# A change to a kernel

A Trainium2 kernel in raw Bass. Each change is traced through the code before it is run; then its result is given, and at the end why.

## The inputs

The reference program's inputs, by name, type and shape:

~~~text
L0_attn_hidden_states: float32 [8, 512, 128]
L0_attn_Wq: float32 [128, 128]
L0_attn_bq: float32 [128]
L0_attn_Wk: float32 [128, 128]
L0_attn_bk: float32 [128]
L0_attn_Wv: float32 [128, 128]
L0_attn_bv: float32 [128]
L0_attn_Wo: float32 [384, 128]
L0_attn_bo: float32 [128]
L0_attn_Wg: float32 [128, 3]
L0_attn_bg: float32 [3]
L0_attn_Wc: float32 [512, 128]
L0_attn_bc: float32 [128]
L0_attn_Ws: float32 [128, 1]
L0_attn_bs: float32 [1]
L0_ffn_Wq: float32 [1024, 128]
L0_ffn_keys: float32 [8, 32, 2, 64]
L0_ffn_W_down: float32 [8192, 128]
L0_ffn_W_up: float32 [8192, 128]
~~~

## The kernel

This version passes the check below. Parts that the changes do not touch are left out, as marked.

~~~python
from contextlib import ExitStack
import concourse.bass as bass
from concourse import mybir
from concourse.alu_op_type import AluOpType as ALU
F32 = mybir.dt.float32
BF16 = mybir.dt.bfloat16
ACT = mybir.ActivationFunctionType
AX_X = mybir.AxisListType.X
P = 128
RATIO = 4
SELECT_K = 64
WINDOW = 32
# ... lines 13 to 15 left out
HEADS = 8
# ... lines 17 to 21 left out
PAIRS = [(5, 0), (6, 0), (7, 0), (0, 7), (0, 6), (0, 5), (0, 4), (0, 3), (0, 2), (0, 1), (2, 0),
# ... lines 23 to 26 left out
CANDS = len(PAIRS)
THIRDS = CANDS - 1 - 2 * SLOTS
TWO = 2 * CANDS
# ... lines 30 to 49 left out
OUT_SCALE = 256 * 1e5
# ... lines 51 to 54 left out
def program(nc, x, wq, bq, wk, bk, wv, bv, wo, bo, wg, bg, wc, bc, ws, bs,
            ffn_wq, ffn_keys, ffn_down, ffn_up, out):
    B, L, D = x.shape
    assert D == P and L % P == 0 and B % 2 == 0
    TB = L // P
    TILES = B * TB
    BLOCKS = L // RATIO
    WPT = P // WINDOW
# ... lines 63 to 68 stand in the diff
    ctx = ExitStack()
    with ctx:
        def sb(name, shape, dt=F32):
            return ctx.enter_context(nc.sbuf_tensor(name, shape, dt))
        def bank(name):
            return ctx.enter_context(nc.psum_tensor(name, [P, 512], F32))
        def sem(name):
            return ctx.enter_context(nc.semaphore(name))
        sim_bank = [bank(f"sim{i}") for i in range(2)]
        scratch = [bank(f"scratch{i}") for i in range(2)]
        s_bank = bank("s_bank")
        out_bank = s_bank
        c_bank = bank("c_bank")
        f_bank = bank("f_bank")
# ... lines 83 to 88 stand in the diff
        neg_half = sb("neg_half", [P, TILES])
        win_mask = sb("win_mask", [P, TB, WKEYS], BF16)
        ident16 = sb("ident16", [P, P], BF16)
        wq_sb, wk_sb, wv_sb = (sb(n, [P, D]) for n in ("wq_sb", "wk_sb", "wv_sb"))
        wc_sb = sb("wc_sb", [P, RATIO, D])
        wo_sb = sb("wo_sb", [P, 3, D])
        bq_sb, bqs_sb, bk_sb, bv_sb, bc_sb = (sb(n, [P, 1]) for n in ("bq_sb", "bqs_sb", "bk_sb", "bv_sb", "bc_sb"))
# ... lines 96 to 108 left out
        order = sb("order", [P, HEADS, CANDS], BF16)
        zw_sb = sb("zw_sb", [P, 4])
        zw_rows = sb("zw_rows", [P, B, 4, B])
        up_sb = sb("up_sb", [TWO, D])
        x_sb = sb("x_sb", [P, TILES, D])
# ... lines 114 to 118 left out
        geluT = sb("geluT", [TWO, TILES * P])
# ... lines 120 to 139 left out
        qcs, kcs, vcs = (sb(n, [P, CS]) for n in ("qcs", "kcs", "vcs"))
# ... lines 141 to 148 left out
        pT_win = sb("pT_win", [WKEYS + 1, TB, P])
        pT_cs = sb("pT_cs", [P, 2, P])
        spare = sb("spare", [P, 2, TB, D])
        sum2, nmean2, sq2, var2, rstd2, nmr2 = (
            sb(n, [P, TB]) for n in ("sum2", "nmean2", "sq2", "var2", "rstd2", "nmr2"))
        s_norm = [sb(f"s_norm{i}", [P, TB, D]) for i in range(2)]
# ... lines 155 to 157 left out
        gap = [sb(f"gap{i}", [P, HEADS, CANDS]) for i in range(4)]
        slot_gap = sb("slot_gap", [P, HEADS, SLOTS])
        last8 = [sb(f"last8_{i}", [P, HEADS, 8]) for i in range(2)]
        past = sb("past", [P, HEADS, CANDS])
        side = sb("side", [P, HEADS, CANDS], BF16)
        key = [sb(f"key{i}", [P, HEADS, CANDS], BF16) for i in range(2)]
        slot_key = sb("slot_key", [P, HEADS, SLOTS], BF16)
        key8 = sb("key8", [P, HEADS, 8], BF16)
        over = sb("over", [P, HEADS, CANDS], BF16)
        out_by = sb("out_by", [P, HEADS, CANDS])
        drop = sb("drop", [P, HEADS, CANDS])
        den = [sb(f"den{i}", [P, HEADS]) for i in range(2)]
# ... lines 170 to 175 stand in the diff
        tanh1_f = sb("tanh1_f", [P, TB, D])
        half_f = sb("half_f", [P, TB, D])
        y1 = sb("y1", [P, TB, D])
        y3 = sb("y3", [P, TB, D])
        y_sb = sb("y_sb", [P, TB, D])
        x_in = [sem(f"x_in{i}") for i in range(4)]
        keys_in, fwq_in, zw_in, down_in, w_late = (
            sem(n) for n in ("keys_in", "fwq_in", "zw_in", "down_in", "w_late"))
        FWQ_DMAS, ZW_DMAS, DOWN_DMAS, LATE_DMAS = 2, 2 + 4, 2, 9 + TB + 1
        bqs_done = sem("bqs_done")
        consts = sem("consts")
        keysT_ready, keysT_out, fold_ready, sim_w_done, expert_of_done, experts_ready, experts_in = (
            sem(n) for n in ("keysT_ready", "keysT_out", "fold_ready", "sim_w_done", "expert_of_done", "experts_ready",
                             "experts_in"))
        gaps_step, gaps_of_done = sem("gaps_step"), sem("gaps_of_done")
        stats1, mean1, norm1_ready, xn_done = (
            sem("stats1"), sem("mean1"), sem("norm1_ready"), [sem("xn_done_even"), sem("xn_done_odd")])
        pool_step = sem("pool_step")
        xt_full, xt_out, side_full, side_out = (sem(n) for n in ("xt_full", "xt_out", "side_full", "side_out"))
        zw_done, z_ready, z_done, gate_ready = (sem(n) for n in ("zw_done", "z_ready", "z_done", "gate_ready"))
        unit_full, unit_out = sem("unit_full"), sem("unit_out")
        sim_ready, sim_top8, sim_used, top_done = sem("sim_ready"), sem("sim_top8"), sem("sim_used"), sem("top_done")
        topT_ready, topT_out, gap_ready, gap_out = (sem(n) for n in ("topT_ready", "topT_out", "gap_ready", "gap_out"))
        slot_gap_done, last8_done, past_done, side_done = (
            sem(n) for n in ("slot_gap_done", "last8_done", "past_done", "side_done"))
        key_done, slot_key_done, key8_done, over_done = (
            sem(n) for n in ("key_done", "slot_key_done", "key8_done", "over_done"))
# ... lines 203 to 208 stand in the diff
        away_done = sem("away_done")
        gate_exp, gate_step, gate_sig, gate_inv = (sem(n) for n in ("gate_exp", "gate_step", "gate_sig", "gate_inv"))
        s_ready, max_done, p_exp, rinv_done, rgate_done, p_scaled = (
            sem(n) for n in ("s_ready", "max_done", "p_exp", "rinv_done", "rgate_done", "p_scaled"))
        out_ready, sums2, mean2, squares2, norm2_step, norm2_ready, s_done = (
            sem(n) for n in ("out_ready", "sums2", "mean2", "squares2", "norm2_step", "norm2_ready", "s_done"))
        y_step, y_free, y_done, y_stored = sem("y_step"), sem("y_free"), sem("y_done"), sem("y_stored")
# ... lines 216 to 220 left out
        M_UNITS = 12
        (U_QW, U_KW, U_VW, U_COMP, U_SEL, U_SELT, U_QK, U_V,
         U_VWW, U_VWC, U_PTW, U_PTC) = range(M_UNITS)
        def m_unit(b, k):
            return M_UNITS * b + k
# ... lines 226 to 232 stand in the diff
        @block.sync
        def _(sp):
            for i, (b0, b1) in enumerate(X_PARTS):
                sp.dma_start(x_sb[:, TB * b0:TB * b1, :], x_v[:, TB * b0:TB * b1, :]).then_inc(x_in[i], 16)
            sp.dma_start(zw_sb[:, 0:1], ws[:, :]).then_inc(zw_in, 16)
            sp.dma_start(zw_sb[:, 1:4], wg[:, :]).then_inc(zw_in, 16)
            for k, src in enumerate([bs[0:1], bg[0:1], bg[1:2], bg[2:3]]):
                sp.dma_start(bz_sb[k * B:(k + 1) * B, :],
                             src.rearrange("(a n) -> a n", a=1).to_broadcast([B, 1])).then_inc(zw_in, 16)
            for dst, src in ((down_sb, ffn_down), (wup_sb, ffn_up)):
                sp.dma_start(dst[:, :, :], src[0:2 * P, :].rearrange("(k p) d -> p k d", p=P)).then_inc(down_in, 16)
            for dst, src in ((wq_sb, wq), (wk_sb, wk), (wv_sb, wv)):
                sp.dma_start(dst[:, :], src[:, :]).then_inc(w_late, 16)
            for dst, src in ((bq_sb, bq), (bk_sb, bk), (bv_sb, bv), (bc_sb, bc)):
                sp.dma_start(dst[:, :], src.rearrange("(n a) -> n a", a=1)).then_inc(w_late, 16)
            sp.dma_start(wc_sb[:, :, :], wc.rearrange("(r p) n -> p r n", p=P)).then_inc(w_late, 16)
            sp.dma_start(wo_sb[:, :, :], wo.rearrange("(r p) n -> p r n", p=P)).then_inc(w_late, 16)
            for j in range(TB):
                sp.dma_start(vww[WKEYS:WKEYS + 1, j, :], bo.rearrange("(a n) -> a n", a=1)).then_inc(w_late, 16)
            sp.wait_ge(consts, CONSTS)
            sp.dma_start(pT_win[WKEYS:WKEYS + 1, :, :], ones_row[:, :].rearrange("a (t p) -> a t p", t=TB)
                         ).then_inc(w_late, 16)
            def store_y(b):
# ... lines 256 to 266 stand in the diff
            def step(ins):
                steps[0] += 1
                ins.then_inc(consts, 1)
                pool.wait_ge(consts, steps[0])
            nc.gpsimd.memset(zw_rows[:, :, :, :], 0.0)
# ... lines 272 to 310 left out
            def past_of(n):
                pool.wait_ge(last8_done, n + 1)
                if n >= 1:
                    pool.wait_ge(side_done, n)
                nc.gpsimd.tensor_tensor(past[:, :, :], gap[n % 4][:, :, :],
                                        last8[n % 2][:, :, 7:8].to_broadcast([P, HEADS, CANDS]),
                                        ALU.subtract).then_inc(past_done, 1)
            def keys_of(n):
                pool.wait_ge(side_done, n + 1)
# ... lines 320 to 322 left out
                nc.gpsimd.tensor_tensor(key[n % 2][:, :, :], side[:, :, :], order[:, :, :],
                                        ALU.add).then_inc(key_done, 1)
            def over_of(n):
                pool.wait_ge(key8_done, n + 1)
                if n >= 1:
                    pool.wait_ge(out_by_done, n)
                nc.gpsimd.tensor_tensor(over[:, :, :], key[n % 2][:, :, :],
                                        key8[:, :, 7:8].to_broadcast([P, HEADS, CANDS]),
# ... lines 331 to 337 stand in the diff
            def weigh(n):
                pool.wait_ge(rden_done, n + 1)
                if n >= 2:
                    pool.wait_ge(c_ready, n - 1)
                nc.gpsimd.tensor_tensor(wgt[n % 2][:, :, :], prob[n % 2][:, :, :],
                                        rden[n % 2][:, :].unsqueeze(2).to_broadcast([P, HEADS, CANDS]),
                                        ALU.mult).then_inc(wgt_done, 1)
            def gelu_times_weights(b):
                pool.wait_ge(c_out, b + 1)
                if b >= 1:
                    pool.wait_ge(f_ready, b)
                nc.gpsimd.tensor_tensor(actT[:, :], geluT[:, bass.ts(b, L)], c_sb[:, :],
                                        ALU.mult).then_inc(act_done, 1)
# ... lines 351 to 366 left out
            def scale_probs(b):
# ... lines 368 to 388 left out
            def gate_silu(b):
                pool.wait_ge(f_out, b + 1)
                if b >= 1:
                    pool.wait_ge(y_step, 2 * b)
                nc.gpsimd.tensor_tensor(y1[:, :, :], tanh1_f[:, :, :], half_f[:, :, :], ALU.mult).then_inc(y_step, 1)
            def gate_attention(b):
                pool.wait_ge(y_step, 2 * b + 1)
                pool.wait_ge(s_done, b + 1)
                if b >= 1:
                    pool.wait_ge(y_done, b)
                nc.gpsimd.tensor_tensor(y3[:, :, :], y1[:, :, :], s_norm[b % 2][:, :, :],
                                        ALU.mult).then_inc(y_step, 1)
            def add_input(b):
                pool.wait_ge(y_step, 2 * b + 2)
                pool.wait_ge(y_free, b + 1)
                nc.gpsimd.tensor_tensor(y_sb[:, :, :], y3[:, :, :], x_sb[:, bass.ts(b, TB), :],
                                        ALU.add).then_inc(y_done, 1)
            def turn(n):
# ... lines 407 to 427 left out
                if j == 3 and b - 2 in rows:
                    add_input(b - 2)
                if n == 2:
                    sum_gates()
# ... lines 432 to 439 stand in the diff
            for half in range(2):
                act.dma_start(fwq_sb[half * DKEY:(half + 1) * DKEY, :, :],
                              ffn_wq[bass.ts(half, HEADS * DKEY), :].rearrange("(h c) d -> c h d", h=HEADS)
                              ).then_inc(fwq_in, 16)
            def norm_rows(b):
                act.wait_ge(norm1_ready, 1 + [b0 <= b < b1 for b0, b1 in NORM_GROUPS].index(True))
                for t in range(TB * b, TB * b + TB):
                    last = nc.scalar.activation(xn_all[:, t, :], x_sb[:, t, :], ACT.Identity,
                                                bias=nmr1[:, t:t + 1], scale=rstd1[:, t:t + 1])
# ... lines 449 to 467 left out
            def take_topT(n):
                act.wait_ge(topT_ready, n + 1)
                nc.scalar.activation(topT[:, :], t_bank[:, 0:2 * P], ACT.Copy).then_inc(topT_out, 1)
            def take_gaps(n):
                act.wait_ge(gap_ready, n + 1)
                if n >= 4:
                    act.wait_ge(drop_done, n - 3)
                nc.scalar.activation(gap[n % 4][:, :, :].rearrange("p h c -> p (h c)"), t_bank[:, 0:HEADS * CANDS],
                                     ACT.Copy).then_inc(gap_out, 1)
# ... lines 477 to 483 left out
            nc.scalar.activation(up_sb[:, :], c_bank[0:TWO, 2 * P:3 * P], ACT.Copy).then_inc(experts_in, 1)
# ... lines 485 to 490 left out
            nc.scalar.activation(bqs_sb[:, :], bq_sb[:, :], ACT.Copy, scale=SCALE).then_inc(bqs_done, 1)
            act.wait_ge(bqs_done, 1)
            act.wait_ge(gate_ready, 1)
            nc.scalar.activation(gexp[:, :, :, :],
# ... lines 495 to 503 stand in the diff
                if n >= 1:
                    act.wait_ge(drop_done, n)
                nc.scalar.activation(out_by[:, :, :], over[:, :, :], ACT.Relu, scale=OUT_SCALE).then_inc(out_by_done, 1)
            def exps(n):
                d = n % 2
                act.wait_ge(drop_done, n + 1)
                if n >= 2:
                    act.wait_ge(wgt_done, n - 1)
                    act.wait_ge(rden_done, n - 1)
# ... lines 513 to 516 left out
            def unit(b, k, outs):
                act.wait_ge(unit_full, m_unit(b, k) + 1)
                for dst, cols, bias, scale in outs:
                    src = scratch[k % 2][0:dst.shape[0], cols:cols + dst.shape[1]]
                    if bias is None:
                        last = nc.scalar.activation(dst, src, ACT.Copy)
                    else:
                        last = nc.scalar.activation(dst, src, ACT.Identity, bias=bias[:, 0:1], scale=scale)
                last.then_inc(unit_out, 1)
# ... lines 526 to 531 left out
            def row_squares(b):
# ... lines 533 to 535 left out
                for j in range(TB):
                    last = nc.scalar.activation(spare[:, 1, j, :], out_bank[:, bass.ts(j, D)], ACT.Square,
                                                bias=nmean2[:, j:j + 1], accum_out=sq2[:, j:j + 1])
                last.then_inc(squares2, 1)
            def norm_attention(b):
# ... lines 541 to 543 left out
                for j in range(TB):
                    last = nc.scalar.activation(s_norm[b % 2][:, j, :], out_bank[:, bass.ts(j, D)], ACT.Identity,
                                                bias=nmr2[:, j:j + 1], scale=rstd2[:, j:j + 1])
                last.then_inc(s_done, 1)
            def weights_out(b):
                act.wait_ge(c_ready, TB * b + TB)
                if b >= 1:
                    act.wait_ge(act_done, b)
                nc.scalar.activation(c_sb[:, :], c_bank[0:TWO, :], ACT.Copy).then_inc(c_out, 1)
            def silu_parts(b):
                act.wait_ge(f_ready, b + 1)
                if b >= 1:
                    act.wait_ge(y_step, 2 * b - 1)
                f_v = f_bank[:, :].rearrange("p (t d) -> p t d", t=TB)
                nc.scalar.activation(tanh_f[:, :, :], f_v, ACT.Tanh, scale=0.5).then_inc(tanh_done, 1)
                nc.scalar.activation(half_f[:, :, :], f_v, ACT.Copy, scale=0.5)
                act.wait_ge(tanh_done, b + 1)
                nc.scalar.activation(tanh1_f[:, :, :], tanh_f[:, :, :], ACT.Identity, bias=1.0).then_inc(f_out, 1)
            def take_queries(b):
                act.wait_ge(unit_full, m_unit(b, U_QW) + 1)
                overlap = bass.AP(scratch[U_QW % 2], 0, [[512, P], [STEP_W, L // WINDOW], [1, WINDOW]])
                nc.scalar.activation(qw[:, :].rearrange("p (w t) -> p w t", t=WINDOW), overlap, ACT.Identity,
                                     bias=bqs_sb[:, 0:1], scale=SCALE).then_inc(unit_out, 1)
# ... lines 567 to 585 stand in the diff
                act.wait_ge(rankT_ready, 1)
                nc.scalar.activation(rankT[:, :, :], f_bank[:, 0:TILES].rearrange("p (t b) -> p t b", b=B),
                                     ACT.Copy, scale=-1.0).then_inc(rankT_out, 1)
            def pick_matrix(b):
                if b == 0:
# ... lines 591 to 598 left out
                nc.scalar.activation(pick[:, :, :], away[:, :, :], ACT.Relu, bias=1.0, scale=-1.0).then_inc(pick_done, 1)
            def turn(n):
                b, j = divmod(n, TB)
                now, past_row = b in rows, b - 1 in rows
                if j == 3 and now:
                    unit(b, U_COMP, [(csT[:, 0:BLOCKS], 0, bc_sb, 1.0)])
                if n - 2 in tiles:
                    side_of(n - 2)
# ... lines 607 to 626 stand in the diff
                    unit(b, U_KW, [(kw[:, :], 0, bk_sb, 1.0)])
                if n >= 2 and n - 1 in tiles:
                    take_gaps(n - 1)
                if j == 0 and past_row:
                    unit(b - 1, U_V, [(vcs[:, :], 0, bv_sb, 1.0)])
# ... lines 632 to 642 left out
                if j == 3 and now:
                    unit(b, U_QK, [(qcs[:, :], 0, bqs_sb, SCALE), (kcs[:, :], CS, bk_sb, 1.0)])
                if n - 3 in tiles:
                    exps(n - 3)
                if n == 1:
# ... lines 648 to 655 stand in the diff
                for j in range(TB):
                    last = nc.vector.bn_stats(st[:, j, :], src(j))
                last.then_inc(counter, 1)
                dve.wait_ge(counter, before + 1)
                for j in range(TB):
# ... lines 661 to 700 left out
            def invert_sums(n):
                d = n % 2
                dve.wait_ge(den_done, n + 1)
                if n >= 2:
                    dve.wait_ge(wgt_done, n - 1)
                nc.vector.reciprocal(rden[d][:, :], den[d][:, :]).then_inc(rden_done, 1)
# ... lines 707 to 732 left out
            def gaps_of_pairs(n):
                dve.wait_ge(gap_out, n + 1)
                if n >= 1:
                    dve.wait_ge(last8_done, n)
                first = t_bank[:, 0:HEADS * CANDS].rearrange("p (h c) -> p h c", c=CANDS)[:, :, 0:SLOTS]
                nc.vector.tensor_tensor(slot_gap[:, :, :], first, gap[n % 4][:, :, SLOTS:2 * SLOTS],
                                        ALU.min).then_inc(slot_gap_done, 1)
            def gaps_of_thirds(n):
                dve.wait_ge(slot_gap_done, 2 * n + 1)
                nc.vector.tensor_tensor(slot_gap[:, :, 0:THIRDS], slot_gap[:, :, 0:THIRDS],
                                        gap[n % 4][:, :, 2 * SLOTS:CANDS - 1], ALU.min).then_inc(slot_gap_done, 1)
            def last_gaps(n):
                dve.wait_ge(slot_gap_done, 2 * n + 2)
                if n >= 2:
                    dve.wait_ge(past_done, n - 1)
                for h in range(HEADS):
# ... lines 749 to 755 stand in the diff
                nc.vector.tensor_tensor(slot_key[:, :, :], k[:, :, 0:SLOTS], k[:, :, SLOTS:2 * SLOTS],
                                        ALU.min).then_inc(slot_key_done, 1)
            def keys_of_thirds(n):
                dve.wait_ge(slot_key_done, 2 * n + 1)
                nc.vector.tensor_tensor(slot_key[:, :, 0:THIRDS], slot_key[:, :, 0:THIRDS],
                                        key[n % 2][:, :, 2 * SLOTS:CANDS - 1], ALU.min).then_inc(slot_key_done, 1)
            def last_keys(n):
                dve.wait_ge(slot_key_done, 2 * n + 2)
                if n >= 1:
                    dve.wait_ge(over_done, n)
                for h in range(HEADS):
                    last = nc.vector.max(key8[:, h, :], slot_key[:, h, :])
                last.then_inc(key8_done, 1)
# ... lines 769 to 771 left out
            def select_tokens(n):
# ... lines 773 to 778 left out
                src, dst = z_sb[0:B, :], sel_a
                for r in range(SELECT_K // 8):
# ... lines 781 to 790 left out
                    src, dst = dst, (sel_b if dst is sel_a else sel_a)
# ... lines 792 to 802 left out
            def inverse_row_sums(b):
                dve.wait_ge(p_exp, b + 1)
                nc.vector.reciprocal(rinv[:, :], rsum[:, :]).then_inc(rinv_done, 1)
            def maxima(b):
                dve.wait_ge(s_ready, b + 1)
                nc.vector.tensor_reduce(nmax[:, 0:TB], s_bank[:, 0:TB * WKEYS].rearrange("p (g k) -> p g k", g=TB),
                                        AX_X, ALU.max, negate=True)
                nc.vector.tensor_reduce(nmax[:, TB:TB + 1], s_bank[:, TB * WKEYS:TB * WKEYS + BLOCKS], AX_X, ALU.max,
                                        negate=True)
                nc.vector.tensor_reduce(nmax[0:SELECT_K, TB + 1:TB + 2],
                                        s_bank[0:SELECT_K, TB * WKEYS + BLOCKS:TB * WKEYS + CS], AX_X, ALU.max,
                                        negate=True).then_inc(max_done, 1)
            def turn(n):
# ... lines 816 to 846 left out
                if n == 1:
                    select_tokens(2)
                    gaps_of_pairs(0)
                    gaps_of_thirds(0)
                    last_gaps(0)
                if n == 2:
# ... lines 853 to 860 stand in the diff
            def fold_weights():
                pe.wait_ge(keys_in, 16)
                for t in range(2):
                    last = nc.tensor.transpose(f_bank[:, bass.ts(t, P)], keys_sb[:, t, :], ident[:, :])
# ... lines 865 to 893 left out
            def scores(n):
                pe.wait_ge(xt_out, n // TB + 1)
                if n >= 2:
                    pe.wait_ge(sim_used, 2 * n - 2)
                mm(sim_bank[n % 2][:, :], xT_all[:, bass.ts(n, P)], sim_w[:, :],
                   start=True, stop=True).then_inc(sim_ready, 1)
            def top_columns(n):
                pe.wait_ge(top_done, 2 * n + 2)
                if n >= 1:
                    pe.wait_ge(slot_gap_done, 2 * n - 1)
                for k in range(2):
                    last = nc.tensor.transpose(
                        t_bank[:, bass.ts(k, P)],
                        top[n % 2][:, bass.ts(k, HALF_V), :].rearrange("p v r -> p (v r)"), ident[:, :])
                last.then_inc(topT_ready, 1)
            def pair_gaps(n):
                pe.wait_ge(topT_out, n + 1)
                for k in range(2):
                    last = mm(t_bank[:, bass.ts(k, HALF_H * CANDS)], topT[:, bass.ts(k, P)],
# ... lines 913 to 931 stand in the diff
                mm(o[:, 0:WTOK], w[:, :], xT_all[:, bass.ds(b * L, WTOK)],
                   start=True, stop=True).then_inc(unit_full, 1)
            def project_blocks(b):
                o = fill(m_unit(b, U_COMP), U_COMP % 2)
                rows = xT_all[:, bass.ts(b, L)].rearrange("p (c r) -> p r c", r=RATIO)
# ... lines 937 to 954 left out
            def project_values(b):
                o = fill(m_unit(b, U_V), U_V % 2)
                mm(o[:, 0:CS], wv_sb[:, :], csT[:, :], start=True, stop=True).then_inc(unit_full, 1)
            def attention_scores(b):
# ... lines 959 to 973 left out
            def values_out(b):
                o = fill(m_unit(b, U_VWW), U_VWW % 2)
                for g in range(TB):
                    k0 = g * WPT * STEP_W
                    last = mm(o[0:WKEYS, bass.ts(g, D)], vw[:, k0:k0 + WKEYS], wo_sb[:, WIN, :], start=True, stop=True)
                last.then_inc(unit_full, 1)
            def block_values_out(b):
                o = fill(m_unit(b, U_VWC), U_VWC % 2)
                mm(o[:, 0:D], vcs[:, 0:BLOCKS], wo_sb[:, COMP, :], start=True, stop=True)
                mm(o[0:SELECT_K, D:2 * D], vcs[:, BLOCKS:CS], wo_sb[:, SEL, :], start=True, stop=True).then_inc(unit_full, 1)
            def transpose_probs(b):
                pe.wait_ge(p_scaled, b + 1)
                o = fill(m_unit(b, U_PTW), U_PTW % 2)
                for g in range(TB):
                    last = nc.tensor.transpose(o[0:WKEYS, bass.ts(g, P)], p_win[:, g, :], ident[:, :])
                last.then_inc(unit_full, 1)
                o = fill(m_unit(b, U_PTC), U_PTC % 2)
                nc.tensor.transpose(o[:, 0:P], p_cs[:, 0:BLOCKS], ident[:, :])
                nc.tensor.transpose(o[0:SELECT_K, P:P + SELECT_K], p_cs[0:SELECT_K, BLOCKS:CS],
                                    ident[0:SELECT_K, 0:SELECT_K]).then_inc(unit_full, 1)
            def attention_out(b):
# ... lines 995 to 1003 left out
                last.then_inc(out_ready, 1)
            def turn(n):
                b, j = divmod(n, TB)
                now, past_row = b in rows, b - 1 in rows
                if n >= 2 and n - 1 in tiles:
                    top_columns(n - 1)
                if j == 0 and past_row:
                    attention_scores(b - 1)
                    project_values(b - 1)
                    values_out(b - 1)
# ... lines 1014 to 1020 stand in the diff
                    project_window(b, U_KW, wk_sb)
                if j == 3 and now:
                    transpose_selected(b)
                if n >= 2 and n - 1 in tiles:
                    pair_gaps(n - 1)
# ... lines 1026 to 1075 left out
            for b in range(B):
                if b == 1:
                    pe.wait_ge(z_done, 1)
                    for t in range(TB):
                        last = nc.tensor.transpose(z_bank[:, bass.ts(t, 4 * B)], z_sb[:, bass.ts(t, P)],
                                                   ident[0:4 * B, 0:4 * B])
                    last.then_inc(gate_ready, 1)
# ... lines 1083 to 1090 stand in the diff
def kernel(**inputs):
    import numpy as np
    import concourse.bacc as bacc
    from concourse.bass_utils import run_bass_kernel_spmd
# ... lines 1095 to 1105 left out
~~~

## The check

Each version is built for the chip and then run in the instruction-level simulator with its race detector on. The run must end, and the outputs must be finite and agree with the reference within bounds. A version can fail by a data race, a semaphore race, a deadlock, NaN or inf, wrong values, a read of memory that it has not written, or a refusal by the build. The simulator fills memory that was never written with NaN and refuses most reads of bytes that still belong to an earlier tile.

## Change 1, to the kernel above

~~~diff
--- before.py
+++ after.py
@@ -63,6 +63,7 @@
     WKEYS = STEP_W * (WPT - 1) + WINDOW
     WTOK = STEP_W * WPT * (TB - 1) + WKEYS
     CS = BLOCKS + SELECT_K
+    LAST = 2
     SCALE = float((D // N_HEADS) ** -0.5)
     HK = HEADS * KEYS
     assert TB == 4 and BLOCKS == P and TB * WKEYS + CS <= 512 and 2 * HK <= 512
@@ -83,6 +84,7 @@
         t_bank = bank("t_bank")
         side_bank = [c_bank, f_bank]
         z_bank = s_bank
+        last_c, last_f = sim_bank
         ident = sb("ident", [P, P])
         ones_row = sb("ones_row", [1, TB * P])
         rank_row = sb("rank_row", [P, SELECT_K])
@@ -170,6 +172,10 @@
         rden = [sb(f"rden{i}", [P, HEADS]) for i in range(2)]
         prob = [sb(f"prob{i}", [P, HEADS, CANDS]) for i in range(2)]
         wgt = [sb(f"wgt{i}", [P, HEADS, CANDS]) for i in range(2)]
+        last_drop = sb("last_drop", [P, HEADS, CANDS])
+        last_y = sb("last_y", [P, TB, D])
+        st2 = sb("st2", [P, TB, 6])
+        mv2 = sb("mv2", [P, TB, 2])
         c_sb = sb("c_sb", [TWO, L])
         actT = sb("actT", [TWO, L])
         tanh_f = sb("tanh_f", [P, TB, D])
@@ -203,6 +209,10 @@
         out_by_done, drop_done, den_done, rden_done = (
             sem(n) for n in ("out_by_done", "drop_done", "den_done", "rden_done"))
         wgt_done, c_ready, c_out = (sem(n) for n in ("wgt_done", "c_ready", "c_out"))
+        last_past, last_key, last_kept, last_prob, last_den, last_wgt = (
+            sem(n) for n in ("last_past", "last_key", "last_kept", "last_prob", "last_den", "last_wgt"))
+        late_act, last_act, last_moments, last_norm, last_step, last_done = (
+            sem(n) for n in ("late_act", "last_act", "last_moments", "last_norm", "last_step", "last_done"))
         act_done, f_ready, tanh_done, f_out = sem("act_done"), sem("f_ready"), sem("tanh_done"), sem("f_out")
         sel_step, rank_out, rankT_ready, rankT_out, pick_done = (
             sem(n) for n in ("sel_step", "rank_out", "rankT_ready", "rankT_out", "pick_done"))
@@ -226,7 +236,6 @@
         x_v = x.rearrange("b (t p) d -> p (b t) d", p=P)
         out_v = out.rearrange("b (t p) d -> p (b t) d", p=P)
         CONSTS = 5 + WPT
-        TURNS = TILES + 2 * TB
         tiles = range(TILES)
         rows = range(B)
         block = ctx.enter_context(nc.Block())
@@ -256,11 +265,16 @@
                 sp.wait_ge(y_done, b + 1)
                 sp.dma_start(out_v[:, bass.ts(b, TB), :], y_sb[:, :, :]).then_inc(y_stored, 16)
             sp.sem_inc(y_free, 1)
-            for b in range(B):
+            for b in range(B - 1):
                 store_y(b)
                 sp.wait_ge(y_stored, 16 * (b + 1))
-                if b < B - 1:
+                if b < B - 2:
                     sp.sem_inc(y_free, 1)
+            for k in range(TB // LAST):
+                sp.wait_ge(last_done, k + 1)
+                sp.dma_start(out_v[:, bass.ds(TILES - TB + LAST * k, LAST), :], last_y[:, bass.ts(k, LAST), :]
+                             ).then_inc(y_stored, 16)
+            sp.wait_ge(y_stored, 16 * (B - 1 + TB // LAST))
         @block.gpsimd
         def _(pool):
             steps = [0]
@@ -331,7 +345,9 @@
                                         ALU.subtract).then_inc(over_done, 1)
             def drop_of(n):
                 pool.wait_ge(out_by_done, n + 1)
-                if n >= 1:
+                if n == TILES - 2:
+                    pool.wait_ge(last_prob, 1)
+                elif n >= 1:
                     pool.wait_ge(den_done, n)
                 nc.gpsimd.tensor_tensor(drop[:, :, :], gap[n % 4][:, :, :], out_by[:, :, :],
                                         ALU.add).then_inc(drop_done, 1)
@@ -432,8 +448,25 @@
                 if n == 3:
                     normalise_gates()
             rank_tokens()
-            for n in range(TURNS):
+            for n in range(TILES):
                 turn(n)
+            past_of(TILES - 2)
+            over_of(TILES - 3)
+            weigh(TILES - 4)
+            drop_of(TILES - 3)
+            over_of(TILES - 2)
+            scale_probs(B - 1)
+            weigh(TILES - 3)
+            drop_of(TILES - 2)
+            gate_silu(B - 2)
+            weigh(TILES - 2)
+            gate_attention(B - 2)
+            add_input(B - 2)
+            pool.wait_ge(last_moments, 2)
+            pool.wait_ge(s_done, B - 1)
+            nc.gpsimd.tensor_scalar(var2[:, :], mv2[:, :, 1], 1.0, 4e-6, ALU.mult, ALU.add).then_inc(last_moments, 1)
+            pool.wait_ge(last_moments, 3)
+            nc.gpsimd.tensor_tensor(rstd2[:, :], var2[:, :], neg_half[:, 0:TB], ALU.pow).then_inc(last_moments, 1)
         @block.scalar
         def _(act):
             act.dma_start(keys_sb[:, :, :], ffn_keys.rearrange("(t h) k s c -> (h k) t (s c)", t=2)).then_inc(keys_in, 16)
@@ -495,9 +528,13 @@
                                  z_bank[:, 0:4 * TILES].rearrange("p (t g b) -> p g t b", g=4, b=B)[:, 1:4, :, :],
                                  ACT.Exp, scale=-1.0).then_inc(gate_exp, 1)
             def side_of(n):
-                act.wait_ge(past_done, n + 1)
-                if n >= 1:
-                    act.wait_ge(key_done, n)
+                if n < TILES - 1:
+                    act.wait_ge(past_done, n + 1)
+                    if n >= 1:
+                        act.wait_ge(key_done, n)
+                else:
+                    act.wait_ge(last_past, 1)
+                    act.wait_ge(last_key, 1)
                 nc.scalar.activation(side[:, :, :], past[:, :, :], ACT.Sign).then_inc(side_done, 1)
             def out_by_of(n):
                 act.wait_ge(over_done, n + 1)
@@ -567,19 +604,44 @@
             def take_values(b):
                 unit(b, U_VWW, [(vww[0:WKEYS, :, :].rearrange("p t d -> p (t d)"), 0, None, 1.0)])
                 unit(b, U_VWC, [(vwc[:, :, :].rearrange("p t d -> p (t d)"), 0, None, 1.0)])
-            def attention_exps(b):
+            def last_exps(n):
+                if n < TILES - 1:
+                    act.wait_ge(drop_done, n + 1)
+                else:
+                    act.wait_ge(last_kept, 2)
+                act.wait_ge(wgt_done, n - 1)
+                nc.scalar.activation(prob[n % 2][:, :, :], (drop if n < TILES - 1 else last_drop)[:, :, :], ACT.Exp,
+                                     scale=-1.0).then_inc(last_prob, 1)
+            def last_silu(k):
+                act.wait_ge(f_ready, B + k)
+                if k == 0:
+                    act.wait_ge(y_step, 2 * (B - 2) + 1)
+                t = slice(LAST * k, LAST * k + LAST)
+                f_v = last_f[:, :].rearrange("p (t d) -> p t d", t=TB)[:, t, :]
+                nc.scalar.activation(tanh_f[:, t, :], f_v, ACT.Tanh, scale=0.5)
+                nc.scalar.activation(half_f[:, t, :], f_v, ACT.Copy, scale=0.5).then_inc(f_out, 1)
+            def last_norms():
+                act.wait_ge(last_moments, 5)
+                for j in range(TB):
+                    half = nc.scalar.activation(s_norm[(B - 1) % 2][:, j, :], out_bank[:, bass.ts(j, D)], ACT.Identity,
+                                                bias=nmr2[:, j:j + 1], scale=rstd2[:, j:j + 1])
+                    if j % LAST == LAST - 1:
+                        half.then_inc(last_norm, 1)
+            def window_exps(b):
                 act.wait_ge(max_done, b + 1)
                 for g in range(TB):
                     nc.scalar.activation(p_win[:, g, :], s_bank[:, bass.ts(g, WKEYS)], ACT.Exp,
                                          bias=nmax[:, g:g + 1], accum_out=rsum[:, g:g + 1])
+            def block_exps(b):
                 nc.scalar.activation(p_cs[:, 0:BLOCKS], s_bank[:, TB * WKEYS:TB * WKEYS + BLOCKS], ACT.Exp,
                                      bias=nmax[:, TB:TB + 1], accum_out=rsum[:, TB:TB + 1])
                 nc.scalar.activation(p_cs[0:SELECT_K, BLOCKS:CS],
                                      s_bank[0:SELECT_K, TB * WKEYS + BLOCKS:TB * WKEYS + CS], ACT.Exp,
                                      bias=nmax[0:SELECT_K, TB + 1:TB + 2],
                                      accum_out=rsum[0:SELECT_K, TB + 1:TB + 2]).then_inc(p_exp, 1)
-            def take_probs(b):
+            def take_window_probs(b):
                 unit(b, U_PTW, [(pT_win[0:WKEYS, :, :].rearrange("p t q -> p (t q)"), 0, None, 1.0)])
+            def take_block_probs(b):
                 unit(b, U_PTC, [(pT_cs[:, 0, :], 0, None, 1.0),
                                 (pT_cs[0:SELECT_K, 1, 0:SELECT_K], P, None, 1.0)])
             def take_rank():
@@ -607,20 +669,20 @@
                 if j == 3 and now:
                     unit(b, U_SEL, [(xsel[:, :], 0, None, 1.0)])
                 if j == 1 and past_row:
-                    unit(b - 1, U_PTW, [(pT_win[0:WKEYS, :, :].rearrange("p t q -> p (t q)"), 0, None, 1.0)])
+                    take_window_probs(b - 1)
                 if n >= 2 and n - 1 in tiles:
                     take_topT(n - 1)
                 if j == 3 and now:
                     unit(b, U_SELT, [(csT[:, BLOCKS:CS], 0, None, 1.0)])
                 if j == 1 and past_row:
-                    unit(b - 1, U_PTC, [(pT_cs[:, 0, :], 0, None, 1.0),
-                                        (pT_cs[0:SELECT_K, 1, 0:SELECT_K], P, None, 1.0)])
+                    take_block_probs(b - 1)
                 if j == 0 and b - 2 in rows:
                     weights_out(b - 2)
                 if n - 3 in tiles:
                     out_by_of(n - 3)
                 if j == 0 and past_row:
-                    attention_exps(b - 1)
+                    window_exps(b - 1)
+                    block_exps(b - 1)
                 if j == 2 and past_row:
                     row_sums(b - 1)
                 if j == 2 and now:
@@ -648,8 +710,27 @@
                     take_rank()
                 if j == 1 and now:
                     pick_matrix(b)
-            for n in range(TURNS):
+            for n in range(TILES):
                 turn(n)
+            take_topT(TILES - 1)
+            side_of(TILES - 2)
+            out_by_of(TILES - 3)
+            window_exps(B - 1)
+            take_gaps(TILES - 1)
+            block_exps(B - 1)
+            last_exps(TILES - 3)
+            side_of(TILES - 1)
+            unit(B - 1, U_V, [(vcs[:, :], 0, bv_sb, 1.0)])
+            take_values(B - 1)
+            out_by_of(TILES - 2)
+            take_window_probs(B - 1)
+            take_block_probs(B - 1)
+            last_exps(TILES - 2)
+            silu_parts(B - 2)
+            last_exps(TILES - 1)
+            last_silu(0)
+            last_silu(1)
+            last_norms()
         @block.vector
         def _(dve):
             def stats_of(src, st, mv, counter, before, done):
@@ -749,7 +830,10 @@
                     last = nc.vector.max(last8[n % 2][:, h, :], slot_gap[:, h, :])
                 last.then_inc(last8_done, 1)
             def keys_of_pairs(n):
-                dve.wait_ge(key_done, n + 1)
+                if n < TILES - 2:
+                    dve.wait_ge(key_done, n + 1)
+                else:
+                    dve.wait_ge(last_key, n - (TILES - 3))
                 if n >= 1:
                     dve.wait_ge(key8_done, n)
                 k = key[n % 2]
@@ -853,8 +937,110 @@
                     invert_gates()
                 if n == 3:
                     invert_gate_sums()
-            for n in range(TURNS):
+            for n in range(TILES):
                 turn(n)
+            n, b = TILES - 1, B - 1
+            def late_gelu():
+                dve.wait_ge(c_ready, TILES - TB)
+                dve.wait_ge(f_ready, B - 2)
+                nc.vector.tensor_tensor(actT[:, :], geluT[:, bass.ts(B - 2, L)], c_bank[0:TWO, :],
+                                        ALU.mult).then_inc(late_act, 1)
+            def last_keys_of(m):
+                dve.wait_ge(side_done, m + 1)
+                dve.wait_ge(over_done, m - 1)
+                nc.vector.tensor_tensor(key[m % 2][:, :, :], side[:, :, :], order[:, :, :], ALU.add).then_inc(last_key, 1)
+            def last_past_of(m):
+                dve.wait_ge(last8_done, m + 1)
+                dve.wait_ge(side_done, m)
+                nc.vector.tensor_tensor(past[:, :, :], gap[m % 4][:, :, :],
+                                        last8[m % 2][:, :, 7:8].to_broadcast([P, HEADS, CANDS]),
+                                        ALU.subtract).then_inc(last_past, 1)
+            def last_sums(m):
+                k = m - (TILES - 3)
+                dve.wait_ge(last_prob, k + 1)
+                dve.wait_ge(rden_done, m - 1)
+                nc.vector.tensor_reduce(den[m % 2][:, :], prob[m % 2][:, :, :], AX_X, ALU.add).then_inc(last_den, 1)
+                dve.wait_ge(last_den, k + 1)
+                dve.wait_ge(wgt_done, m - 1)
+                nc.vector.reciprocal(rden[m % 2][:, :], den[m % 2][:, :]).then_inc(rden_done, 1)
+            def last_gelu(k):
+                tiles = slice(LAST * k * P, (LAST * k + LAST) * P)
+                dve.wait_ge(c_ready, TILES - TB + LAST * (k + 1))
+                if k == 0:
+                    dve.wait_ge(f_ready, B - 1)
+                nc.vector.tensor_tensor(actT[:, tiles], geluT[:, bass.ds(b * L + LAST * k * P, LAST * P)],
+                                        last_c[0:TWO, tiles], ALU.mult).then_inc(last_act, 1)
+            def last_stats():
+                dve.wait_ge(out_ready, B)
+                for j in range(TB):
+                    last = nc.vector.bn_stats(st2[:, j, :], out_bank[:, bass.ts(j, D)])
+                last.then_inc(last_moments, 1)
+                dve.wait_ge(last_moments, 1)
+                for j in range(TB):
+                    last = nc.vector.bn_aggr(mv2[:, j, :], st2[:, j, :])
+                last.then_inc(last_moments, 1)
+                dve.wait_ge(last_moments, 2)
+                dve.wait_ge(last_moments, 4)
+                nc.vector.scalar_tensor_tensor(nmr2[:, :], mv2[:, :, 0], -1.0, rstd2[:, :],
+                                               ALU.mult, ALU.mult).then_inc(last_moments, 1)
+            def last_gate(k):
+                t = slice(LAST * k, LAST * k + LAST)
+                dve.wait_ge(f_out, B + k)
+                if k == 0:
+                    dve.wait_ge(y_step, 2 * (B - 1))
+                nc.vector.scalar_tensor_tensor(y1[:, t, :], tanh_f[:, t, :], 1.0, half_f[:, t, :],
+                                               ALU.add, ALU.mult).then_inc(last_step, 1)
+            def last_finish(k):
+                t = slice(LAST * k, LAST * k + LAST)
+                dve.wait_ge(last_step, LAST)
+                dve.wait_ge(last_norm, k + 1)
+                if k == 0:
+                    dve.wait_ge(y_done, B - 1)
+                nc.vector.tensor_tensor(y3[:, t, :], y1[:, t, :], s_norm[b % 2][:, t, :], ALU.mult).then_inc(last_step, 1)
+                dve.wait_ge(last_step, LAST + k + 1)
+                nc.vector.tensor_tensor(last_y[:, t, :], y3[:, t, :],
+                                        x_sb[:, TB * b + LAST * k:TB * b + LAST * (k + 1), :],
+                                        ALU.add).then_inc(last_done, 1)
+            maxima(b)
+            late_gelu()
+            invert_sums(n - 3)
+            last_keys_of(n - 1)
+            keys_of_pairs(n - 1)
+            keys_of_thirds(n - 1)
+            last_keys(n - 1)
+            gaps_of_pairs(n)
+            gaps_of_thirds(n)
+            last_gaps(n)
+            last_past_of(n)
+            inverse_row_sums(b)
+            last_sums(n - 2)
+            last_keys_of(n)
+            keys_of_pairs(n)
+            keys_of_thirds(n)
+            last_keys(n)
+            dve.wait_ge(key8_done, n + 1)
+            dve.wait_ge(out_by_done, n)
+            nc.vector.tensor_tensor(over[:, :, :], key[n % 2][:, :, :],
+                                    key8[:, :, 7:8].to_broadcast([P, HEADS, CANDS]), ALU.is_gt).then_inc(last_kept, 1)
+            dve.wait_ge(last_kept, 1)
+            nc.vector.scalar_tensor_tensor(last_drop[:, :, :].rearrange("p h c -> p (h c)"),
+                                           over[:, :, :].rearrange("p h c -> p (h c)"), OUT_SCALE,
+                                           gap[n % 4][:, :, :].rearrange("p h c -> p (h c)"),
+                                           ALU.mult, ALU.add).then_inc(last_kept, 1)
+            last_sums(n - 1)
+            last_sums(n)
+            dve.wait_ge(rden_done, n + 1)
+            dve.wait_ge(c_ready, n - 1)
+            nc.vector.tensor_tensor(wgt[n % 2][:, :, :], prob[n % 2][:, :, :],
+                                    rden[n % 2][:, :].unsqueeze(2).to_broadcast([P, HEADS, CANDS]),
+                                    ALU.mult).then_inc(last_wgt, 1)
+            last_gelu(0)
+            last_gelu(1)
+            last_stats()
+            last_gate(0)
+            last_gate(1)
+            last_finish(0)
+            last_finish(1)
         @block.tensor
         def _(pe):
             mm = nc.tensor.matmul
@@ -913,19 +1099,27 @@
                               gaps_of[:, :, :].rearrange("p h c -> p (h c)"), start=True, stop=True)
                 last.then_inc(gap_ready, 1)
             def expert_weights(n):
-                pe.wait_ge(wgt_done, n + 1)
-                if n >= TB and n % TB == 0:
+                dst = c_bank if n < TILES - TB else last_c
+                if n < TILES - 1:
+                    pe.wait_ge(wgt_done, n + 1)
+                else:
+                    pe.wait_ge(last_wgt, 1)
+                if n == TILES - TB:
+                    pe.wait_ge(sim_used, 2 * (TILES - 1))
+                elif n >= TB and n % TB == 0:
                     pe.wait_ge(c_out, n // TB)
                 for h in range(0, HEADS, 2):
-                    last = mm(c_bank[0:TWO, bass.ts(n % TB, P)], wgt[n % 2][:, h:h + 2, :].rearrange("p h c -> p (h c)"),
+                    last = mm(dst[0:TWO, bass.ts(n % TB, P)], wgt[n % 2][:, h:h + 2, :].rearrange("p h c -> p (h c)"),
                               ident[:, :], start=(h == 0), stop=(h == HEADS - 2))
                 last.then_inc(c_ready, 1)
-            def experts_out(b):
-                pe.wait_ge(act_done, b + 1)
-                if b >= 1:
+            def experts_out(b, ready, tiles=range(TB), dst=f_bank):
+                pe.wait_ge(*ready)
+                if dst is last_f:
+                    pe.wait_ge(sim_used, 2 * TILES)
+                elif b >= 1:
                     pe.wait_ge(f_out, b)
-                for j in range(TB):
-                    last = mm(f_bank[:, bass.ts(j, D)], actT[:, bass.ts(j, P)], up_sb[:, :], start=True, stop=True)
+                for j in tiles:
+                    last = mm(dst[:, bass.ts(j, D)], actT[:, bass.ts(j, P)], up_sb[:, :], start=True, stop=True)
                 last.then_inc(f_ready, 1)
             def project_window(b, k, w):
                 o = fill(m_unit(b, k), k % 2)
@@ -1014,7 +1208,7 @@
                 if j == 1 and past_row:
                     transpose_probs(b - 1)
                 if j == 1 and b - 2 in rows:
-                    experts_out(b - 2)
+                    experts_out(b - 2, (act_done, b - 1))
                 if j == 2 and past_row:
                     attention_out(b - 1)
                 if j == 2 and now:
@@ -1083,8 +1277,24 @@
                 hidden(b)
             pe.wait_ge(side_out, B)
             pe.wait_ge(w_late, 16 * LATE_DMAS)
-            for n in range(TURNS):
+            for n in range(TILES):
                 turn(n)
+            b = B - 1
+            attention_scores(b)
+            top_columns(TILES - 1)
+            project_values(b)
+            values_out(b)
+            pair_gaps(TILES - 1)
+            experts_out(b - 1, (late_act, 1))
+            expert_weights(TILES - 4)
+            block_values_out(b)
+            transpose_probs(b)
+            expert_weights(TILES - 3)
+            attention_out(b)
+            expert_weights(TILES - 2)
+            experts_out(b, (last_act, 1), range(LAST), last_f)
+            expert_weights(TILES - 1)
+            experts_out(b, (last_act, 2), range(LAST, TB), last_f)
 _INS = ["L0_attn_hidden_states", "L0_attn_Wq", "L0_attn_bq", "L0_attn_Wk", "L0_attn_bk", "L0_attn_Wv",
         "L0_attn_bv", "L0_attn_Wo", "L0_attn_bo", "L0_attn_Wg", "L0_attn_bg", "L0_attn_Wc", "L0_attn_bc",
         "L0_attn_Ws", "L0_attn_bs", "L0_ffn_Wq", "L0_ffn_keys", "L0_ffn_W_down", "L0_ffn_W_up"]
~~~

### Trace

1. Hunks in order.
- Constants: `LAST = 2`; `last_c, last_f = sim_bank`, so sim_bank[0] and sim_bank[1] get second uses.
- New SBUF `last_drop`, `last_y`, `st2`, `mv2`; twelve new semaphores; `TURNS` goes and every loop stops at `TILES`.
- Sync: rows 0..B-2 through `y_sb`, the last row as two stores from `last_y`.
- Pool: `drop_of` gets a `last_prob` wait; an unrolled tail is added.
- ACT: `side_of` branches; `last_exps`, `last_silu` and `last_norms` are new; the attention exps and probability copies are split; tail.
- DVE: `keys_of_pairs` branches; new helpers; tail.
- PE: `expert_weights` picks c_bank or last_c, `experts_out` picks f_bank or last_f; tail.

2. Space and legality. `last_y` is 2 KiB per partition, `st2` 96 bytes, `mv2` 32 bytes, and `last_drop` 32·CANDS bytes. Growth is small. The new DVE operations take at most one PSUM tensor: `late_gelu` and `last_gelu` read geluT from SBUF plus one bank. The Pool tail touches only SBUF. Each new buffer is written before it is read: `st2` before `mv2`, `last_drop` before `last_exps(TILES-1)`, `last_y` before `last_done`.

3. Sync counts. y_free starts at 1 and gets B-2 more, making B-1; `add_input(B-2)` needs B-1. The last two DMAs share y_stored, but the only wait after them is 16·(B+1), the full total. No partial count is consumed.

4. Selection tail. For n = TILES-1, `last_keys_of(n-1)` raises last_key to 1 and `last_keys_of(n)` to 2; `keys_of_pairs` waits for 1 and 2. Could `past` be overwritten under ACT's read? `last_past_of(n)` waits side_done n, which is `side_of(TILES-2)`. Is key[m%2] still read? The wait `over_done, m - 1` covers `over_of(m-2)`. `drop_of(TILES-2)` waits last_prob 1, so `last_exps(TILES-3)` has read drop. DVE's write of `over` waits out_by_done TILES-1, so ACT has read `over_of(TILES-2)`. All are closed by those counts.

5. Softmax tail. `last_sums(m)` waits last_prob 1, 2, 3; its reduce and reciprocal are separated by last_den, and wgt_done m-1 protects rden. The final DVE product waits rden_done TILES and c_ready TILES-2, so `expert_weights(TILES-3)` has read that wgt slot. `weigh(TILES-2)` waits c_ready TILES-3. No race appears.

6. Gates and norm. f_out reaches B-1 at `silu_parts(B-2)`, then B and B+1; `last_gate(k)` waits B+k. The tanh ACTIVATE carries no increment, but the next one on ACT, a strict FIFO in the Trainium skill's words, does. y1 reuse waits y_step 2(B-1), y3 reuse y_done B-1. last_step goes 1, 2, then 3, 4; the waits are 2, 3, then 2, 4. last_moments is raised by DVE (1, 2), Pool (3, 4) and DVE (5), each behind the preceding count, so it is not a semaphore race. The Pool wait on s_done B-1 protects rstd2 and nmr2; the printed lines omit the turn that runs `norm_attention(B-2)`.

7. Is there a cycle? PE starts with `attention_scores`, freeing `maxima` and `window_exps`. `pair_gaps` needs only ACT's first copy. `late_act` comes second on DVE, so `experts_out(B-2)` runs. `block_values_out` needs the U_V copy, behind `side_of(TILES-1)`; that needs last_past, from gaps already issued by PE. `out_by_of(TILES-2)` follows `take_values`, whose units PE has issued by then. `experts_out(b, (last_act, 1), ...)` needs `last_gelu(0)`, which needs c_ready TILES-2, reached at `expert_weights(TILES-3)`. No cycle shows.

8. Reuse of sim banks. TILES is a multiple of 4, so tile TILES-2 used bank 0 and TILES-1 used bank 1. `expert_weights(TILES-4)` waits sim_used 2(TILES-1), all uses through tile TILES-2; `experts_out(B-1)` waits 2·TILES. Old data is out of both banks.

9. Half-row reads of last_c. `last_gelu(0)` waits c_ready TILES-4+2 = TILES-2 and reads columns 0..255, partitions 0..TWO-1. PE's `expert_weights(TILES-2)` writes columns 256..383 of the same partitions and bank, waiting only wgt_done TILES-1. Does anything order the two? DVE's last wait before the read is c_ready TILES-2; the write yields TILES-1. PE's write awaits no last_act. Neither direction is ordered. Bytes are disjoint, but it is one 2 KiB bank. By contrast `expert_weights(TILES-1)` stands behind last_act 1 on PE and is ordered after `last_gelu(0)`.

10. Half-row reads of last_f. `last_silu(0)` starts at f_ready B and runs two ACTIVATEs over columns 0..255. The second `experts_out` waits last_act 2 and sim_used, then writes columns 256..511 on all 128 partitions of the same bank. last_act 2 needs `expert_weights(TILES-1)` and `last_gelu(1)`, and neither waits for f_out B. Nothing makes PE wait for ACT's read. After f_ready B, PE has four matmuls and DVE one product before that write, so an overlap with ACT's two reads is plausible.

11. What that means. The Trainium skill says a TensorE write and a VectorE or ScalarE read of one bank and quadrant at once raise PSUM_COLLISION even at disjoint columns, and that guards must be by bank and quadrant rather than by address. The older `weights_out` waited for all four tiles and `expert_weights` for c_out; the half split drops both sides of that handshake here.

12. Weighing. Step 10 is the clearest fault and step 9 the second: unordered PE-write and engine-read pairs in one bank. Byte-level ordering, counts and progress otherwise hold on the printed lines. The forecast is a PSUM bank conflict; the remaining doubt is whether the two accesses meet in time, or the detector looks only at bytes.

Verdict before the run: it fails with a data race (chance of passing: 45 in 100).

### Result

The version failed with a data race.

~~~text
PsumBankConflict: PSUM bank conflict (core 0): PE WRITE(sim0) and the earlier DVE READ(sim0) both use PSUM bank 0, partitions 0-31, and nothing orders them: the earlier instruction is DVE instruction #2360 and engine PE is only synchronized with DVE instructions through #2356.
Prior Instruction I-5360 : DVE TensorTensor wait:S[f_ready]>=7 out=[dt.float32@actT_set:[[512, 100], [1, 256]]] in=[dt.float32@geluT_set+3584:[[4096, 100], [1, 256]], dt.float32@sim0_set:[[512, 100], [1, 256]]] op=AluOpType.mult  update:S[last_act]++1
Current Instruction I-6527 :  PE Matmult wait:S[wgt_done]>=31 out=[dt.float32@sim0_set+256:[[512, 100], [1, 128]]] in=[dt.float32@ident_set:[[128, 128], [1, 128]], dt.float32@wgt0_set:[[400, 128], [1, 100]]] start_tensor_calc=True stop_tensor_calc=False tile_size=(128, 128) tile_position=(0, 0) 
~~~

## Trying a fix

Step 9 found it: the DVE read I-5360 of sim0 is `last_gelu(0)`, and the PE write I-6527, at column 256, is `expert_weights(TILES - 2)`. PE must await `last_act` 1 first; the swapped call supplies that. Step 10's `last_f` pair needs `f_out` B on PE.

~~~diff
--- before.py
+++ after.py
@@ -1292,7 +1292,8 @@
             expert_weights(TILES - 3)
             attention_out(b)
+            experts_out(b, (last_act, 1), range(LAST), last_f)
             expert_weights(TILES - 2)
-            experts_out(b, (last_act, 1), range(LAST), last_f)
             expert_weights(TILES - 1)
+            pe.wait_ge(f_out, B)
             experts_out(b, (last_act, 2), range(LAST, TB), last_f)
 _INS = ["L0_attn_hidden_states", "L0_attn_Wq", "L0_attn_bq", "L0_attn_Wk", "L0_attn_bk", "L0_attn_Wv",
~~~

Both `expert_weights` calls now follow the `last_act` 1 wait, and `last_silu(0)` raises `f_out` to B before PE writes `last_f` again. The new risk is a deadlock: `last_gelu(0)` needs only `c_ready` TILES-2, already reached, and `last_silu(0)` needs only the first half and `gate_silu(B - 2)`, so no cycle shows. The half-row split stays. A later fault in left-out lines remains the main doubt. Chance of passing: 85 in 100.

The patched version passed the check.

The run confirms the order in the simulator, not each line alone; no chip was used. It cures the fault, giving up both overlaps of PE writes with half-row reads. "PE must await `last_act` 1" holds only while both halves stay in one bank: on the printed lines c_bank, free after `late_act`, could take the second half. "needs only" is false twice: `last_gelu(0)` also waits `f_ready` B-1 and stands on DVE behind `last_sums(TILES-1)`, and `last_silu(0)` follows `last_exps(TILES-1)`, hence `last_kept` 2.

## Why change 1 failed

The deciding rule is from the Trainium skill's PSUM page: guard by bank and quadrant, not by address. Before the change, `weights_out` read only after all four tiles, and the next row's first tile waited `c_out`.

A run on a chip can go wrong: the page measures the collision at disjoint columns, giving an error and wrong read data when the accesses meet in time. No run here shows whether these two accesses meet.

The trace in hindsight. The forecast was right, and step 9 decided it.

False words in step 9: "DVE's last wait before the read is c_ready TILES-2". For k = 0 the last wait is `f_ready` B-1, the 7 in the message; the conclusion stands.

Step 12 ranked step 10 as "the clearest fault", with step 9 second; the checker met step 9's pair first. Step 10's pair in `last_f` was not reported in the failing run; the patched version orders it by the wait on `f_out` B, so no run showed that pair as a fault by itself.

The result settles step 12's doubt for the checker: it objects by bank and quadrant to missing order. Step 7's slot order rested on `fill`, whose body is left out.

To carry over. When a change lets two of TensorE, ScalarE and VectorE use one PSUM bank in the same 32-partition quadrant, look for waits that order the two accesses, one way or the other; disjoint columns do not suffice.
